# A change to a kernel

A Trainium2 kernel in raw Bass. Each change is traced through the code before it is run; then its result is given, and at the end why.

## The inputs

The reference program's inputs, by name, type and shape:

~~~text
x: float32 [16, 64, 128, 128]
L0_conv_spec_w1_r: float32 [64, 64, 16, 16]
L0_conv_spec_w1_i: float32 [64, 64, 16, 16]
L0_conv_spec_w2_r: float32 [64, 64, 16, 16]
L0_conv_spec_w2_i: float32 [64, 64, 16, 16]
L0_conv_conv_w: float32 [64, 64]
L0_conv_conv_b: float32 [64]
L0_conv_k1_base: float32 [64, 64]
L0_conv_k1_spline: float32 [64, 64, 8]
L0_conv_k1_scaler: float32 [64, 64]
L0_conv_k2_base: float32 [64, 64]
L0_conv_k2_spline: float32 [64, 64, 8]
L0_conv_k2_scaler: float32 [64, 64]
~~~

## The kernel

This version passes the check below. Parts that the changes do not touch are left out, as marked.

~~~python
from contextlib import ExitStack
import numpy as np
import concourse.bass as bass
from concourse import mybir
F32 = mybir.dt.float32
ALU = mybir.AluOpType
ACT = mybir.ActivationFunctionType
AX = mybir.AxisListType
P = 128
B, C, H, W = 16, 64, 128, 128
G = 32
CG = C // G
MODES = 16
EPS = 1e-5
ORDER, GRID = 3, 5
KNOT = 2.0 / GRID
NB = GRID + ORDER
EDGE = (NB + ORDER) * KNOT / 2
KNOTS = [(k + 0.5) * KNOT for k in range(NB // 2 + 1)]
NK = len(KNOTS)
F_SILU, F_BELOW, F_CUBES, F_SQUARE, F_CUBE = 0, 1, 2, 2 + 2 * NK, 3 + 2 * NK
NF = 4 + 2 * NK
PAD = ORDER + 1
NS = MODES + 1
NU = 2 * MODES + 1
CH_GRP = 8
N_GRP = C // CH_GRP
SH = MODES // 2
PLACES = SH + 1
MIX_O = 16
MIX_Q = MODES // 2
PAIRS = B // 2
TN = 1024
TH = TN // W
TILES_PAIR = H * W // TN
TILES = PAIRS * TILES_PAIR
MM = 512
RING = 2
HH = TH // 2
ROW_GRP = 4
HG = TH // ROW_GRP
GW = HG * W
WIDE_FROM = 2 * PAIRS + 3
# ... lines 44 to 59 left out
    inv_h = np.stack([np.stack([np.cos(ai), np.sin(ai)], 1), np.stack([-np.sin(ai), np.cos(ai)], 1)], 1)
    inv_h = inv_h.reshape(MODES, 2, 2, 2, H).transpose(0, 2, 1, 3, 4).reshape(4 * MODES, 2, H)
    weight = np.where(ky == 0, 1.0, 2.0)[:, None] / (H * W)
    inv_w = np.concatenate([weight * c.T, -weight * s.T], 0)
    inv_w4 = np.concatenate([inv_w] * 4, 0)
# ... lines 65 to 71 left out
def build(nc, x, w1_r, w1_i, w2_r, w2_i, conv_w, conv_b, k1_base, k1_spline, k1_scaler,
          k2_base, k2_spline, k2_scaler, dft_h, dft_w, inv_h, inv_w, inv_w4, pick, ident, out):
    modes_dram = nc.dram_tensor("modes_scratch", [MODES, 2, 2, B, 2, MIX_Q * C], F32, kind="Internal").ap()
    rows_dram = nc.dram_tensor("rows_scratch", [B, H, 2 * MODES * C], F32, kind="Internal").ap()
    pair_dram = nc.dram_tensor("pair_scratch", [P, PAIRS, P + 2], F32, kind="Internal").ap()
    with ExitStack() as keep:
        def held(name, shape):
            return keep.enter_context(nc.sbuf_tensor(name, shape, F32))
        kan_b = [held(f"kan_b{l}", [P, 1]) for l in range(2)]
        turned_w = held("turned_w", [P, NF + 1, 2, C])
        kan_w = [turned_w[:, 0:NF, l, :] for l in range(2)]
        conv_two = turned_w[:, NF, 0, :]
        conv_bias = held("conv_bias", [P, 1])
        inv_w_sb = held("inv_w_sb", [P, 2, W])
        first_half(nc, locals())
        x_ring = held("x_ring", [P, RING, TN])
        rows_t = held("rows_t", [P, 2, HH, C])
        pair_t = [held(f"pair_t{p}", [P, P + 2]) for p in range(2)]
        x_loaded = keep.enter_context(nc.semaphore("x_loaded"))
        rows_loaded = keep.enter_context(nc.semaphore("rows_loaded"))
        second_half(nc, locals())
def first_half(nc, t):
    with ExitStack() as ctx:
        def sb(name, shape):
            return ctx.enter_context(nc.sbuf_tensor(name, shape, F32))
        modes = sb("modes", [P, PLACES, 2, 2 * MODES, B])
        stats = sb("stats", [P, B, G, 6])
        big = sb("big", [P, 4, C * W])
        rs_own = sb("rs_own", [P, 2, B])
        rs_neg = sb("rs_neg", [P, 2, B])
        pick_sb = sb("pick_sb", [P, G])
        mix_loaded = [[ctx.enter_context(nc.semaphore(f"mix_loaded{g}{part}")) for part in range(2)] for g in range(2)]
        t = dict(t, modes=modes, stats=stats, big=big, rs_own=rs_own, rs_neg=rs_neg, pick_sb=pick_sb,
                 mix_loaded=mix_loaded)
        forward(nc, t)
        statistics_and_mix(nc, t)
def load_mix_weights(sp, t, dst, g, part, o_first, o_end):
    src = ((t["w1_r"], t["w1_i"]), (t["w2_r"], t["w2_i"]))[g][part]
    for o0 in range(o_first, o_end, MIX_O):
        for half in range(2):
            x0 = SH * (half if g == 0 else 1 - half)
            sp.dma_start(dst[half * C:(half + 1) * C, o0:o0 + MIX_O, :, :],
                         src[:, o0:o0 + MIX_O, x0:x0 + SH, :]).then_inc(t["mix_loaded"][g][part], 16)
def place(j):
    if isinstance(j, int):
        return j // TILES_PAIR, j % TILES_PAIR, j % RING, j % 2
    return (j >> 4) & (PAIRS - 1), j & (TILES_PAIR - 1), j & (RING - 1), j & 1
def tile_in_dram(a, pair, k):
    v = a.rearrange("(p i) c (t h) w -> p (i c) t (h w)", i=2, h=TH)
    return v[bass.ds(pair, 1), :, bass.ds(k, 1), :].rearrange("p c t n -> (p c) (t n)")
def load_tile(sp, t, where, own, wide):
    load_x(sp, t, where, own)
    if wide:
        load_rows_wide(sp, t, where)
    else:
        load_rows(sp, t, where)
def load_rows_wide(sp, t, where):
    pair, k, slot, par = where
    rows_in = t["rows_dram"].rearrange("(p i) (t g e) (q o) -> p i t e g q o", i=2, g=ROW_GRP, e=HG, o=C)
    wide = t["rows_t"][:].rearrange("p a h o -> p a (h o)")
    for e in range(HG):
        for i in range(2):
            at = (e * 2 + i) * C
            dst = wide[:, bass.ds(par, 1), at:at + C].rearrange("p a o -> p (a o)")
            src = rows_in[bass.ds(pair, 1), i, bass.ds(k, 1), e].rearrange("p t g q o -> (p t g) q o")
            sp.dma_start(dst, src).then_inc(t["rows_loaded"], 16)
def load_x(sp, t, where, own):
    pair, k, slot, par = where
    sp.dma_start(t["pair_t"][own][:], t["pair_dram"][:, bass.ds(pair, 1), :].rearrange("p a k -> p (a k)"))\
      .then_inc(t["x_loaded"], 16)
    x_in = t["x"].rearrange("(p i) c (t n h) w -> p t n c i (h w)", i=2, n=2, h=HH)
    for n in range(2):
        dst = t["x_ring"][n * C:(n + 1) * C, bass.ds(slot, 1), :].rearrange("c a (i m) -> c (a i) m", i=2)
        sp.dma_start(dst, x_in[bass.ds(pair, 1), bass.ds(k, 1), n].rearrange("p t c i m -> (p t c) i m"))\
          .then_inc(t["x_loaded"], 16)
def load_rows(sp, t, where):
    pair, k, slot, par = where
    rows_in = t["rows_dram"].rearrange("(p i) (t n h) (q o) -> p i t n q h o", i=2, n=2, h=HH, o=C)
    for n in range(2):
        for i in range(2):
            at = n * C + i * 2 * MODES
            dst = t["rows_t"][at:at + 2 * MODES, bass.ds(par, 1), :, :].rearrange("q a h o -> q (a h) o")
            sp.dma_start(dst, rows_in[bass.ds(pair, 1), i, bass.ds(k, 1), n].rearrange("p t q h o -> (p t q) h o"))\
              .then_inc(t["rows_loaded"], 16)
def spline_weights(nc, dve, w, worked):
    links = [0]
    def link(ins):
        links[0] += 1
        ins.then_inc(worked, 1)
        dve.wait_ge(worked, links[0])
# ... lines 162 to 203 left out
def forward(nc, t):
    modes, stats, big = t["modes"], t["stats"], t["big"]
    with ExitStack() as ctx:
        def sb(name, shape):
            return ctx.enter_context(nc.sbuf_tensor(name, shape, F32))
        def sem(name):
            return ctx.enter_context(nc.semaphore(name))
        HALF = CH_GRP // 2
# ... lines 212 to 214 left out
        def early(*shape):
            n = int(np.prod(shape))
            part = big[:, 2, taken[0]:taken[0] + n]
            taken[0] += n
            assert taken[0] <= C * W
            return part if len(shape) == 1 else part.rearrange("p (a b) -> p a b", b=shape[1])
        wide = NB + 2 * PAD
        kan = {"spline": early(C, NB), "scaler": early(C), "padded": early(C, wide), "both": early(NK, C),
               "inner": early(4, C), "sums": early(2, C), "mats": early(NF + 1, C), "bias": early(1)}
        kan["diff"] = [early(C, wide - 1 - k) for k in range(PAD)]
        flat = [sb(f"flat{i}", [P, HALF, W]) for i in range(2)]
        freq = sb("freq", [P, 2, NU, C])
        dft_h_sb = sb("dft_h_sb", [P, 2, C])
        dft_w_sb = sb("dft_w_sb", [P, 2, 4 * MODES])
        eye = sb("eye_all", [P, P])
        along_h = [ctx.enter_context(nc.psum_tensor(f"along_h{i}", [P, HALF, W], F32)) for i in range(4)]
        turned = [ctx.enter_context(nc.psum_tensor(f"planes{i}", [P, HALF, P], F32)) for i in range(2)]
        along_w = ctx.enter_context(nc.psum_tensor("along_w", [P, PLACES, 2, 2 * MODES], F32))
        weights_ps = [turned[i][:].rearrange("p f (l o) -> p f l o", l=2) for i in range(2)]
        TURNS = [(f, min(f + 4, NF + 1)) for f in range(0, NF + 1, 4)]
        img_loaded = [[sem(f"img_loaded{p}{k}") for k in range(N_GRP)] for p in range(2)]
        tables_loaded = sem("tables_loaded")
        along_h_done, flat_ready = sem("along_h_done"), sem("flat_ready")
# ... lines 238 to 240 left out
        natural_loaded, consts_loaded, padded_clear = sem("natural_loaded"), sem("consts_loaded"), sem("padded_clear")
# ... lines 242 to 244 left out
        block = ctx.enter_context(nc.Block())
        def chunk(k):
            return slice(k * HALF, (k + 1) * HALF)
        @block.sync
        def _(sp):
            def load(par, b, k):
                src = t["x"][bass.ds(b, 1)].rearrange("a (g r) (h t) w -> (r h) (a g) (t w)", r=2, t=2)
                sp.dma_start(img[:, par, chunk(k), :, :].rearrange("p g t w -> p g (t w)"),
                             src[:, chunk(k), :]).then_inc(img_loaded[par][k], 16)
            sp.dma_start(dft_h_sb[:], t["dft_h"]).then_inc(tables_loaded, 16)
            load(0, 0, 0)
            sp.dma_start(eye[:], t["ident"]).then_inc(tables_loaded, 16)
            sp.dma_start(dft_w_sb[:], t["dft_w"]).then_inc(tables_loaded, 16)
            for l, (b_, s_, c_) in enumerate(((t["k1_base"], t["k1_spline"], t["k1_scaler"]),
                                              (t["k2_base"], t["k2_spline"], t["k2_scaler"]))):
                own = slice(l * C, (l + 1) * C)
                sp.dma_start(kan["spline"][own], s_).then_inc(natural_loaded, 16)
                sp.dma_start(kan["scaler"][own], c_).then_inc(natural_loaded, 16)
                sp.dma_start(kan["mats"][own, F_SILU, :], b_).then_inc(natural_loaded, 16)
                sp.dma_start(kan["mats"][own, NF, :], t["conv_w"]).then_inc(natural_loaded, 16)
            for k in range(1, N_GRP):
                load(0, 0, k)
            for k in range(N_GRP):
                load(1, 1, k)
            for d in range(2):
                sp.dma_start(t["conv_bias"][d * C:(d + 1) * C, :],
                             t["conv_b"].rearrange("(c a) -> c a", a=1)).then_inc(consts_loaded, 16)
            sp.dma_start(t["inv_w_sb"][:], t["inv_w"]).then_inc(consts_loaded, 16)
            sp.dma_start(t["pick_sb"][:], t["pick"]).then_inc(consts_loaded, 16)
            sp.wait_ge(mats_ready, 1)
            for l in range(2):
                for d in range(2):
                    sp.dma_start(t["kan_b"][l][d * C:(d + 1) * C, :],
                                 kan["bias"][l * C:(l + 1) * C]).then_inc(consts_loaded, 16)
            def next_image(b2, par):
                for k in range(N_GRP):
                    sp.wait_ge(along_h_done, N_GRP * b2 + (N_GRP // 2 * (par - 2) + k // 2 + 1))
                    sp.sem_inc(seen_by_sp, 1)
                    sp.wait_ge(stats_ready, 2 * N_GRP * b2 + (N_GRP * (par - 2) + k + 1))
                    sp.sem_inc(seen_by_sp, 1)
                    load(par, 2 * b2 + par, k)
            with sp.Fori(1, B // 2) as b2:
                for par in range(2):
                    next_image(b2, par)
            sp.wait_ge(consts_loaded, 128)
            sp.wait_ge(weights_turned, len(TURNS))
            load_mix_weights(sp, t, weights[:, 2], 0, 0, 0, C)
            load_mix_weights(sp, t, weights[:, 3], 0, 1, 0, C // 2)
        @block.vector
        def _(dve):
            def keep(b):
                dve.wait_ge(along_w_done, b + 3)
                for s0, s1 in ((0, SH), (SH, PLACES)):
                    ins = nc.vector.tensor_copy(
                        modes[:, s0:s1, :, :, bass.ds(b, 1)].rearrange("p s g m b -> p (s g m) b"),
                        along_w[:, s0:s1, :, :].rearrange("p s g (m b) -> p (s g m) b", b=1))
                ins.then_inc(modes_kept, 1)
            def image(b, b2, par):
                for k in range(N_GRP):
                    dve.wait_ge(img_loaded[par][k], 16 * (b2 + 1))
                    for g in range(k * HALF, (k + 1) * HALF):
                        ins = nc.vector.bn_stats(stats[:, bass.ds(b, 1), g, :],
                                                 img[:, par, g, :, :].rearrange("p t w -> p (t w)"))
                    ins.then_inc(stats_ready, 1)
            nc.vector.memset(kan["padded"], 0.0).then_inc(padded_clear, 1)
            dve.wait_ge(padded_clear, 1)
            dve.wait_ge(natural_loaded, 128)
            spline_weights(nc, dve, kan, worked)
            dve.sem_inc(mats_ready, 1)
            image(0, 0, 0)
            with dve.Fori(0, B // 2 - 1) as b2:
                image(2 * b2 + 1, b2, 1)
                keep(2 * b2)
                image(2 * b2 + 2, b2 + 1, 0)
                keep(2 * b2 + 1)
            image(B - 1, B // 2 - 1, 1)
            keep(B - 2)
            keep(B - 1)
        @block.tensor
        def _(pe):
            def h(b, b2, par, k):
                for q in range(2):
                    pe.wait_ge(img_loaded[par][2 * k + q], 16 * (b2 + 1))
                pe.wait_ge(flat_ready, N_GRP * b + (2 * k + 2))
                pe.sem_inc(seen_by_pe, 1)
                for rows2 in range(2):
# ... lines 331 to 338 left out
            def turn(b, k):
                pe.wait_ge(flat_ready, N_GRP * b + (k + 5))
                pe.wait_ge(freq_ready, N_GRP * b + (k + 1))
                for c in range(HALF):
                    ins = nc.tensor.transpose(turned[k % 2][:, c, :], flat[k % 2][:, c, :], eye[:])
                ins.then_inc(turned_done, 1)
# ... lines 345 to 358 left out
            def image(b, b2, par, before=True):
                h(b, b2, par, 0)
                for k in range(1, N_GRP // 2):
                    h(b, b2, par, k)
                    turn(b, 2 * k - 2)
                    turn(b, 2 * k - 1)
                if before:
                    w(b - 1, 1 - par)
                turn(b, N_GRP - 2)
                turn(b, N_GRP - 1)
# ... lines 369 to 375 left out
            for n, (f0, f1) in enumerate(TURNS):
# ... lines 377 to 383 left out
                ins.then_inc(weights_turned, 1)
            pe.wait_ge(weights_kept, len(TURNS))
            with pe.Fori(0, B // 2 - 1) as b2:
                image(2 * b2 + 1, b2, 1)
                image(2 * b2 + 2, b2 + 1, 0)
            image(B - 1, B // 2 - 1, 1)
            w(B - 1, 1)
        @block.scalar
        def _(act):
            def flatten(b, k):
                act.wait_ge(along_h_done, N_GRP // 2 * b + (k // 2 + 1))
                act.wait_ge(turned_done, N_GRP * b + (k + 1))
                nc.scalar.activation(flat[k % 2][:], along_h[k % 4][:], ACT.Copy).then_inc(flat_ready, 1)
            def order(b, par, k):
                act.wait_ge(turned_done, N_GRP * b + (k + 3))
                act.wait_ge(along_w_done, b + 1)
                dst = freq[:, par, :, :].rearrange("w u (k q g r) -> w k r u q g", q=2, g=HALF, r=2)[:, k // 2, k % 2]
                src = turned[k % 2][:].rearrange("w g (q u) -> w u q g", q=2)[:, 0:NU]
                nc.scalar.activation(dst, src, ACT.Copy).then_inc(freq_ready, 1)
            def image(b, par):
                flatten(b, 0)
                for k in range(1, N_GRP):
                    flatten(b, k)
                    order(b, par, k - 1)
                order(b, par, N_GRP - 1)
            act.sem_inc(flat_ready, 4)
            act.sem_inc(freq_ready, 2)
            image(0, 0)
            for n, (f0, f1) in enumerate(TURNS):
                act.wait_ge(weights_turned, n + 1)
                nc.scalar.activation(t["turned_w"][:, f0:f1, :, :], weights_ps[n % 2][:, 0:f1 - f0, :, :],
                                     ACT.Copy).then_inc(weights_kept, 1)
            image(1, 1)
            with act.Fori(1, B // 2) as b2:
                for par in range(2):
                    image(2 * b2 + par, par)
def statistics_and_mix(nc, t):
    modes, stats, modes_dram, rs_own, rs_neg, big, pick_sb = (
        t[n] for n in ("modes", "stats", "modes_dram", "rs_own", "rs_neg", "big", "pick_sb"))
    conv_two, conv_bias = t["conv_two"], t["conv_bias"]
    with ExitStack() as ctx:
        def sb(name, shape):
            return ctx.enter_context(nc.sbuf_tensor(name, shape, F32))
        def sem(name):
            return ctx.enter_context(nc.semaphore(name))
        mean_all = sb("mean_all", [P, 1])
        avg = sb("avg", [P, P])
        avg_sq = sb("avg_sq", [P, P])
        mean_bg = sb("mean_bg", [P, B, G])
        dev_or_pairs = sb("dev_or_pairs", [P, max(2 * B * G, PAIRS * (P + 2))])
        dev = dev_or_pairs[:, 0:2 * B * G].rearrange("p (e b g) -> p e b g", e=2, b=B)
        pair_all = dev_or_pairs[:, 0:PAIRS * (P + 2)].rearrange("p (a k) -> p a k", k=P + 2)
        dev_sq = sb("dev_sq", [P, 2, B, G])
        picked = sb("picked", [P, 2, B, G])
        var = sb("var", [P, B])
        root = sb("root", [P, B])
# ... lines 440 to 445 left out
        ps = [ctx.enter_context(nc.psum_tensor(f"mix_ps{x}", [P, MIX_Q * C], F32)) for x in range(SH)]
# ... lines 447 to 451 left out
        rm_ready, bias_done, rs_clear = sem("rm_ready"), sem("bias_done"), sem("rs_clear")
        pair_made, pair_stored = sem("pair_made"), sem("pair_stored")
        parts = big[:].rearrange("p i (o x k) -> p i o x k", x=SH, k=MODES)
        mix_w = [[parts[:, 2], parts[:, 3]], [parts[:, 0], parts[:, 1]]]
        NRM = MODES * 2 * 2 * B
        spare = stats[:].rearrange("p b g k -> p (b g k)")
        normed = [spare[:, u * NRM:(u + 1) * NRM].rearrange("p (k f h b) -> p k f h b", f=2, h=2, b=B) for u in range(2)]
        mixed = [sb(f"mixed{u}", [P, MIX_Q * C]) for u in range(2)]
        normed_ready, mix_done, mix_kept = sem("normed_ready"), sem("mix_done"), sem("mix_kept")
        stored = [sem(f"mix_stored{u}") for u in range(2)]
        block = ctx.enter_context(nc.Block())
        @block.sync
        def _(sp):
            load_mix_weights(sp, t, mix_w[0][1], 0, 1, C // 2, C)
            for part in range(2):
                load_mix_weights(sp, t, mix_w[1][part], 1, part, 0, C)
            sp.wait_ge(pair_made, B + 1)
            sp.dma_start(t["pair_dram"], pair_all).then_inc(pair_stored, 16)
            sp.wait_ge(pair_stored, 16)
        @block.tensor
        def _(pe):
            pe.wait_ge(set_up, 2)
            for eo in range(2):
                ins = nc.tensor.matmul(ps_mean[:], avg[:], stats[:, :, :, 3 * eo + 1], start=(eo == 0), stop=(eo == 1))
            ins.then_inc(mean_done, 1)
            pe.wait_ge(dev_ready, 1)
            for eo in range(2):
                nc.tensor.matmul(ps_var[:], avg_sq[:], stats[:, :, :, 3 * eo + 2], start=(eo == 0), stop=False)
            for eo in range(2):
                ins = nc.tensor.matmul(ps_var[:], avg_sq[:], dev_sq[:, eo], start=False, stop=(eo == 1))
            ins.then_inc(var_done, 1)
            pe.wait_ge(rm_ready, 1)
            for i in range(2):
                rows = slice(i * C, (i + 1) * C)
                ins = nc.tensor.matmul(ps_bias[i][rows, :], conv_two[rows], pair_rm[rows, :], start=True, stop=True,
                                       tile_position=(i * C, i * C))
            ins.then_inc(bias_done, 1)
            pe.sem_inc(mix_done, 2)
            for g in range(2):
                for part in range(2):
                    pe.wait_ge(t["mix_loaded"][g][part], 32 * (C // MIX_O))
                    for x in range(SH):
                        u = x % 2
                        pe.wait_ge(normed_ready, 2 * SH * g + SH * part + x + 1)
                        if g == 1 and part == 0:
                            pe.wait_ge(mix_kept, x + 1)
                        for at in range(MIX_Q):
                            for col in range(2):
                                ky = col * MIX_Q + at
                                ins = nc.tensor.matmul(
                                    ps[x][col * C:(col + 1) * C, at * C:(at + 1) * C],
                                    normed[u][:, ky, :, :, :].rearrange("p f h b -> p (f h b)"), mix_w[g][part][:, :, x, ky],
                                    start=(part == 0 and at == 0), stop=(part == 1), skip_group_check=True,
                                    tile_position=(0, col * C))
                        ins.then_inc(mix_done, 1)
        @block.scalar
        def _(act):
            act.wait_ge(var_ready, 1)
            nc.scalar.activation(root[:], var[:], ACT.Sqrt).then_inc(root_ready, 1)
            for g in range(2):
                for x in range(SH):
                    u, n = x % 2, SH * g + x
                    act.wait_ge(mix_done, 2 * SH * g + SH + x + 3)
                    if n >= 2:
                        act.wait_ge(stored[u], 32 * (n // 2))
                    nc.scalar.activation(mixed[u][:], ps[x][:], ACT.Copy).then_inc(mix_kept, 1)
                    act.wait_ge(mix_kept, n + 1)
                    for col in range(2):
                        nc.scalar.dma_start(modes_dram[n, :, :, :, col, :].rearrange("r h b f -> (r h b) f"),
                                            mixed[u][col * C:(col + 1) * C, :]).then_inc(stored[u], 16)
            for u in range(2):
                act.wait_ge(stored[u], 32 * SH)
        @block.vector
        def _(dve):
            links = [0]
            def link(ins):
                links[0] += 1
                ins.then_inc(chain, 1)
                dve.wait_ge(chain, links[0])
            nc.vector.memset(rs_own[:], 0.0).then_inc(rs_clear, 1)
            nc.vector.memset(rs_neg[:], 0.0).then_inc(rs_clear, 1)
            nc.vector.memset(avg[:], 0.5 / P).then_inc(set_up, 1)
            nc.vector.memset(avg_sq[:], 1.0 / (CG * H * W)).then_inc(set_up, 1)
# ... lines 535 to 541 left out
            def pick_own(k, src, dst):
                link(nc.vector.tensor_tensor(picked[:, k], src[:], pick_sb[:].unsqueeze(1).to_broadcast([P, B, G]),
                                             ALU.mult))
                link(nc.vector.tensor_reduce(dst[:], picked[:, k], AX.X, ALU.add))
# ... lines 546 to 563 left out
            for i in range(2):
                rows = slice(i * C, (i + 1) * C)
                link(nc.vector.tensor_scalar(pair_all[rows, :, P], ps_bias[i][rows, :], -1.0, conv_bias[rows, 0:1],
                                             ALU.mult, ALU.add))
            nc.vector.tensor_scalar(pair_all[:, :, P + 1], pair_all[:, :, P], EDGE, None, ALU.add).then_inc(pair_made, 1)
            for half in range(2):
                own = slice(half * C, (half + 1) * C)
# ... lines 571 to 575 left out
            for g in range(2):
                for pass_ in range(2):
                    with dve.Fori(0, SH // 2) as x2:
                        for u in range(2):
                            place_ = 2 * x2 + u if g == 0 else x2 * -2 + (SH - u)
                            dve.wait_ge(mix_done, 2 * x2 + (2 * SH * g + SH * pass_ + u + 1))
                            here = modes[:, bass.ds(place_, 1), g, :, :].rearrange("p s (k r) b -> p (s k) r b", r=2)
                            takes = ((0, rs_own), (1, rs_own)) if pass_ == 0 else ((1, rs_neg), (0, rs_own))
# ... lines 584 to 588 left out
                    if g == 0 and pass_ == 0:
                        for b in range(B):
                            nc.vector.tensor_scalar(pair_all[:, b // 2, b % 2 * C:(b % 2 + 1) * C], conv_two,
                                                    rs_c[:, b:b + 1], None, ALU.mult).then_inc(pair_made, 1)
def second_half(nc, t):
    x, out, kan_w, kan_b, inv_w_sb, pair_t = (
        t[n] for n in ("x", "out", "kan_w", "kan_b", "inv_w_sb", "pair_t"))
    x_ring, rows, x_loaded, rows_loaded = (t[n] for n in ("x_ring", "rows_t", "x_loaded", "rows_loaded"))
    modes_dram, rows_dram = t["modes_dram"], t["rows_dram"]
    with ExitStack() as ctx:
        def sb(name, shape):
            return ctx.enter_context(nc.sbuf_tensor(name, shape, F32))
        def ps(name):
            return ctx.enter_context(nc.psum_tensor(name, [P, TN], F32))
        def sem(name):
            return ctx.enter_context(nc.semaphore(name))
        above = [sb(f"above{l}", [P, TN]) for l in range(2)]
        below = [sb(f"below{l}", [P, TN]) for l in range(2)]
        S = [sb(f"S{l}", [P, TN]) for l in range(2)]
# ... lines 608 to 616 left out
        y_banks = ctx.enter_context(nc.psum_tensor("y_banks", [P, ROW_GRP * MM], F32))
        y_ps, inv_ps = y_banks[:, 0:TN], y_banks[:, TN:2 * TN]
        l1_ps, l2_ps = ps("l1_ps"), ps("l2_ps")
        K = 4 * MODES
        BANKS = 2 * MODES * C // MM
        FIRST_ROWS = 2 * TH
        inv_h_sb = sb("inv_h_sb", [2 * K, 2, H])
        spec = [sb(f"spec{p}", [2 * K, MODES * C]) for p in range(2)]
        rows_out = [[sb(f"rows{p}{u}", [H, 2 * MODES * C]) for u in range(2)] for p in range(2)]
        inv_h_loaded, first_rows_stored = sem("inv_h_loaded"), sem("first_rows_stored")
        spec_loaded = [sem(f"spec_loaded{p}") for p in range(2)]
        rows_done = [sem(f"rows_done{u}") for u in range(2)]
        rows_kept = [sem(f"rows_kept{u}") for u in range(2)]
        rows_stored = [[sem(f"rows_stored{p}{u}") for u in range(2)] for p in range(2)]
        def inv_bank(n, u):
            wide = (inv_ps, l2_ps, l1_ps, y_ps)[n] if n < BANKS else inv_ps
            return wide[:, u * MM:(u + 1) * MM]
        def l1_of(like):
            return inv_ps if like == 1 else l1_ps
        def round_of(i, like, pos):
            n = BANKS + 2 * (i - 2) + pos if isinstance(i, int) and i >= 2 else None
            return n if n is not None and n < BANKS * PAIRS else None
        def keep_round(eng, n, u, copy):
            pair, k = n // BANKS, n % BANKS
            if k == 0 and pair >= 2:
                eng.wait_ge(rows_stored[pair % 2][u], 16 * (pair // 2))
            eng.wait_ge(rows_done[u], n + 1)
            copy(rows_out[pair % 2][u][:, k * MM:(k + 1) * MM], inv_bank(n, u)).then_inc(rows_kept[u], 1)
        inv_w4_sb = sb("inv_w4_sb", [P, W])
        inv_w4_loaded = sem("inv_w4_loaded")
        def y_src(like):
            if like < WIDE_FROM:
                return y_ps
            return y_banks[:].rearrange("p (g m) -> p g m", m=MM)[:, :, 0:GW]
        def as_groups(a, like):
            return a[:] if like < WIDE_FROM else a[:].rearrange("p (g m) -> p g m", m=GW)
# ... lines 653 to 664 left out
        USES = NK + 1
# ... lines 666 to 669 left out
        first, last = -1, TILES - 1
        LOOP0, LOOP1 = 2 + 2 * PAIRS, TILES - 4
        assert (LOOP1 - LOOP0) % 2 == 0
        def steps(eng, body):
            for i in range(first, LOOP0):
                body(i, i)
            with eng.Fori(0, (LOOP1 - LOOP0) // 2) as turn:
                for u in range(2):
                    body(2 * turn + (LOOP0 + u), LOOP0 + u)
            for i in range(LOOP1, last + 1):
                body(i, i)
        def work(i, like):
            return [(0, i + 1, like + 1)] * (like < last) + [(1, i, like)] * (like >= 0)
        def following(i, like, layer):
            if layer == 0 and like >= 0:
                return 1, i, like, False
            if layer == 0:
                return 0, i + 2, like + 2, True
            if like + 2 <= last:
                return 0, i + 2, like + 2, False
            if like + 1 <= last:
                return 1, i + 1, like + 1, True
            return None
        def tile_of(ring, j):
            slot = j % RING if isinstance(j, int) else j & (RING - 1)
            return ring[:, slot, :] if isinstance(slot, int) else ring[:, bass.ds(slot, 1), :].rearrange("p a n -> p (a n)")
        block = ctx.enter_context(nc.Block())
        @block.sync
        def _(sp):
            def store(where):
                sp.dma_start(tile_in_dram(out, *where[:2]), act_out[:]).then_inc(out_stored, 16)
            def load_spec(pair):
                for u in range(2):
                    sp.dma_start(spec[pair % 2][u * K:(u + 1) * K, :],
                                 modes_dram[:, :, :, 2 * pair + u].rearrange("s r h l f -> (s r h) (l f)"))\
                      .then_inc(spec_loaded[pair % 2], 16)
            def store_rows(pair, u, h0, h1, stored):
                sp.dma_start(rows_dram[2 * pair + u, h0:h1, :], rows_out[pair % 2][u][h0:h1, :]).then_inc(stored, 16)
            load_spec(0)
            sp.dma_start(inv_w4_sb[:], t["inv_w4"]).then_inc(inv_w4_loaded, 16)
            for u in range(2):
                sp.dma_start(inv_h_sb[u * K:(u + 1) * K], t["inv_h"]).then_inc(inv_h_loaded, 16)
            load_x(sp, t, place(0), 0)
            load_spec(1)
            sp.wait_ge(x_loaded, 48)
            load_x(sp, t, place(1), 1)
            for u in range(2):
                sp.wait_ge(rows_kept[u], BANKS)
                store_rows(0, u, 0, FIRST_ROWS, first_rows_stored)
            load_spec(2)
            sp.wait_ge(first_rows_stored, 32)
            load_rows(sp, t, place(0))
            for u in range(2):
                store_rows(0, u, FIRST_ROWS, H, rows_stored[0][u])
            sp.wait_ge(rows_loaded, 64)
            load_rows(sp, t, place(1))
            AHEAD = 4
            for j in range(2, 2 * PAIRS + AHEAD + 1):
                if j == 2 or j % TILES_PAIR == 0:
                    pair = j // TILES_PAIR
                    for u in range(2):
                        sp.wait_ge(rows_stored[pair % 2][u], 16 * (pair // 2 + 1))
                sp.wait_ge(y_done, j)
# ... lines 733 to 746 left out
            LOOPED = 2 * PAIRS + AHEAD + 1
            assert (TILES - 1 - LOOPED) % 2 == 0
            def turn_over(j, own):
                loaded, stored = place(j), place(j - AHEAD)
                sp.wait_ge(y_done, j)
                sp.sem_inc(seen_by_sp, 1)
                load_tile(sp, t, loaded, own, True)
                sp.wait_ge(x_added, 16 * (j - (AHEAD - 1)))
                sp.sem_inc(seen_by_sp, 1)
                store(stored)
# ... lines 757 to 767 left out
        @block.gpsimd
        def _(pool):
            with pool.Fori(0, TILES - 1) as j:
                pool.wait_ge(gelu_ready, j + 1)
                pool.sem_inc(seen_by_pool, 1)
                pool.dma_start(act_out[:], tile_in_dram(x, *place(j)[:2]), accum_op=ALU.add).then_inc(x_added, 16)
        @block.vector
        def _(dve):
            def cubes(layer, tile, like, q):
                dve.wait_ge(offset_ready[layer], NK * tile + (q + 1))
                before = (1, tile - 2, like - 2) if layer == 0 else (0, tile + 1, like + 1)
                if like == 1 and layer == 0:
                    before = (0, tile - 1, like - 1)
                if like == last and layer == 1:
                    before = (1, tile - 1, like - 1)
                if before[2] >= 0:
                    dve.wait_ge(used[before[0]], USES * before[1] + (q + 1))
                for side, distance in enumerate((below, above)):
                    nc.vector.scalar_tensor_tensor(out=cube[q][side][:], in0=distance[layer][:],
                                                   scalar=EDGE - KNOTS[q], in1=offset[layer][q][:], op0=ALU.min,
                                                   op1=ALU.mult).then_inc(cube_ready[layer], 1)
                return before
            def cube_of_x(layer, tile, like, before):
                dve.wait_ge(square_ready[layer], tile + 1)
                if before[2] >= 0:
                    dve.wait_ge(used[before[0]], USES * before[1] + USES)
                nc.vector.scalar_tensor_tensor(out=inner_cube[:], in0=below[layer][:], scalar=EDGE, in1=square[layer][:],
                                               op0=ALU.subtract, op1=ALU.mult).then_inc(cube_ready[layer], 1)
            def step(i, like):
                for pos, (layer, tile, like_) in enumerate(work(i, like)):
                    for q in range(NK):
                        before = cubes(layer, tile, like_, q)
                        if q == 3:
                            n = round_of(i, like, pos - 1) if pos else round_of(i - 1, like - 1, 1)
                            if n is not None:
                                keep_round(dve, n, 1, nc.vector.tensor_copy)
                    cube_of_x(layer, tile, like_, before)
            nc.vector.tensor_scalar(l1_shift[:], kan_b[0][:], EDGE, None, ALU.add).then_inc(shift_ready, 1)
            for n in range(BANKS):
                keep_round(dve, n, 1, nc.vector.tensor_copy)
            steps(dve, step)
            dve.wait_ge(last_x_loaded, 16)
            dve.wait_ge(gelu_ready, TILES)
            nc.vector.tensor_tensor(act_out[:], act_out[:], last_x[:], ALU.add).then_inc(last_x_added, 1)
        @block.scalar
        def _(act):
            def take(layer, tile, par, like):
                if layer == 0:
                    act.wait_ge(y_done, tile + 1)
                    src, shift, bias = y_src(like), pair_t[par][:, P + 1:P + 2], pair_t[par][:, P:P + 1]
                else:
                    act.wait_ge(used[0], USES * tile + USES)
                    src, shift, bias = l1_of(like)[:], l1_shift[:, 0:1], kan_b[0][:, 0:1]
                def to(a):
                    return as_groups(a, like if layer == 0 else 0)
                if like >= 1:
                    act.wait_ge(cube_ready[layer], (2 * NK + 1) * tile)
                nc.scalar.activation(to(above[layer]), src, ACT.Relu, bias=shift).then_inc(above_ready[layer], 1)
                if like >= 1:
                    act.wait_ge(used[layer], USES * tile - (USES - 1))
                nc.scalar.activation(to(S[layer]), src, ACT.Silu, bias=bias).then_inc(S_ready[layer], 1)
            def squares(layer, tile, like):
                act.wait_ge(above_ready[layer], tile + 1)
                nc.scalar.activation(below[layer][:], above[layer][:], ACT.Relu, bias=2 * EDGE,
                                     scale=-1.0).then_inc(below_ready[layer], 1)
                act.wait_ge(below_ready[layer], tile + 1)
                nc.scalar.activation(size[layer][:], below[layer][:], ACT.Abs, bias=EDGE,
                                     scale=-1.0).then_inc(size_ready[layer], 1)
                act.wait_ge(size_ready[layer], tile + 1)
                for q in range(NK):
                    nc.scalar.activation(offset[layer][q][:], size[layer][:], ACT.Square,
                                         bias=-KNOTS[q]).then_inc(offset_ready[layer], 1)
                nc.scalar.activation(square[layer][:], size[layer][:], ACT.Square).then_inc(square_ready[layer], 1)
                if like >= 1:
                    act.wait_ge(used[layer], USES * tile)
                nc.scalar.activation(bowl[layer][:], size[layer][:], ACT.Square,
                                     bias=-2 * EDGE).then_inc(bowl_ready[layer], 1)
            def gelu(j, like):
                act.wait_ge(used[1], USES * j + USES)
                if like >= 1:
                    act.wait_ge(out_stored, 16 * j)
                nc.scalar.activation(act_out[:], l2_ps[:], ACT.Gelu, bias=kan_b[1][:, 0:1]).then_inc(gelu_ready, 1)
            def copy(dst, src):
                return nc.scalar.activation(dst, src, ACT.Copy)
            def step(i, like):
                for pos, (layer, tile, like_) in enumerate(work(i, like)):
                    n = round_of(i, like, pos - 1) if pos else round_of(i - 1, like - 1, 1)
                    if n is not None:
                        keep_round(act, n, 0, copy)
                    after = following(i, like, layer)
                    if after:
                        take(after[0], after[1], after[2] % 2, after[2])
                    if layer == 0 and like >= 1:
                        gelu(i - 1, like - 1)
                    if after:
                        squares(*after[:3])
                if like == last:
                    gelu(last - 1, last - 1)
                    gelu(last, last)
            for n in range(BANKS):
                keep_round(act, n, 0, copy)
            act.wait_ge(shift_ready, 1)
            take(0, 0, 0, 0)
            squares(0, 0, 0)
            steps(act, step)
        @block.tensor
        def _(pe):
            def y(j, par, like):
                pe.wait_ge(x_loaded, 48 * (j + 1))
                pe.wait_ge(rows_loaded, 64 * (j + 1))
                if not isinstance(j, int) or j > 0:
                    pe.wait_ge(S_ready[0], j)
                pe.sem_inc(seen, 1)
                src = tile_of(x_ring, j)
                if like + 2 < WIDE_FROM:
                    ins = y_by_halves(src, par)
                else:
                    ins = y_by_quarters(src, par, like + 2)
                ins.then_inc(y_done, 1)
# ... lines 887 to 902 left out
            def y_by_quarters(src, par, like):
                if like == WIDE_FROM:
                    pe.wait_ge(inv_w4_loaded, 16)
                    for u in range(2):
                        pe.wait_ge(rows_kept[u], BANKS * PAIRS)
# ... lines 908 to 924 left out
            def product(dst, layer, f, src):
                pe.sem_inc(seen, 1)
                for n in range(TN // MM):
                    for r in range(2):
                        rows_, cols = slice(r * C, (r + 1) * C), slice(n * C, (n + 1) * C)
                        ins = nc.tensor.matmul(dst[cols, r * MM:(r + 1) * MM], kan_w[layer][rows_, f, :],
                                               src[rows_, n * MM:(n + 1) * MM], start=(f == 0), stop=(f == NF - 1),
                                               tile_position=(r * C, n * C))
                return ins
            def inverse_round(n):
                pair, k = n // BANKS, n % BANKS
                if k == 0:
                    pe.wait_ge(spec_loaded[pair % 2], 32 * (pair // 2 + 1))
                part, cols = k // (BANKS // 2), k % (BANKS // 2) * MM
                for u in range(2):
                    if pair > 0:
                        pe.wait_ge(rows_kept[u], n)
                    own = slice(u * K, (u + 1) * K)
                    nc.tensor.matmul(inv_bank(n, u), inv_h_sb[own, part, :], spec[pair % 2][own, cols:cols + MM],
                                     start=True, stop=True, tile_position=(u * K, 0)).then_inc(rows_done[u], 1)
            def step(i, like):
# ... lines 946 to 963 left out
                        if q == 1 and n is not None:
                            inverse_round(n)
                    pe.wait_ge(bowl_ready[layer], tile + 1)
                    product(dst, layer, F_SQUARE, bowl[layer])
                    pe.wait_ge(cube_ready[layer], (2 * NK + 1) * tile + (2 * NK + 1))
                    product(dst, layer, F_CUBE, inner_cube).then_inc(used[layer], 1)
            pe.wait_ge(inv_h_loaded, 32)
            for n in range(BANKS):
                inverse_round(n)
            y(0, 0, -2)
            steps(pe, step)
_INS = ["x", "spec_w1_r", "spec_w1_i", "spec_w2_r", "spec_w2_i", "conv_w", "conv_b", "k1_base", "k1_spline",
        "k1_scaler", "k2_base", "k2_spline", "k2_scaler"]
def kernel(**inputs):
# ... lines 978 to 983 left out
    for name in _INS:
        a = _np.ascontiguousarray(inputs[name if name == "x" else f"L0_conv_{name}"])
        arrays[f"in_{name}_dram"] = a
        args.append(nc.dram_tensor(f"in_{name}_dram", a.shape, _mybir.dt.from_np(a.dtype), kind="ExternalInput").ap())
    for name, a in tables().items():
        arrays[f"{name}_dram"] = a
        args.append(nc.dram_tensor(f"{name}_dram", a.shape, _mybir.dt.from_np(a.dtype), kind="ExternalInput").ap())
    out = nc.dram_tensor("out_0_dram", (B, C, H, W), _mybir.dt.float32, kind="ExternalOutput").ap()
# ... lines 992 to 995 left out
~~~

## The check

Each version is built for the chip and then run in the instruction-level simulator with its race detector on. The run must end, and the outputs must be finite and agree with the reference within bounds. A version can fail by a data race, a semaphore race, a deadlock, NaN or inf, wrong values, a read of memory that it has not written, or a refusal by the build. The simulator fills memory that was never written with NaN and refuses most reads of bytes that still belong to an earlier tile. The race detector takes semaphore waits and drains, with what follows from them, as order. Queue order serves between TensorE's matmuls and transposes, except in the row-tile case below; on another engine it does not order a compute instruction's write after an earlier compute instruction's read, whatever the distance. It also counts as data races, when nothing orders them, two engines on one PSUM bank and 32-partition quadrant, reads included; two matmuls from different row tiles of one tiling mode into one bank and quadrant; and two Pool instructions in which different Q7 cores both read or both write the same 16 partitions, the cores being counted from each operand's start partition. A wait on an engine's compute instruction covers its earlier compute instructions. Most reads of SBUF or PSUM bytes last written under another tensor's name are refused, padding included.

## Change 1, to the kernel above

~~~diff
--- before.py
+++ after.py
@@ -29,6 +29,7 @@
 PLACES = SH + 1
 MIX_O = 16
 MIX_Q = MODES // 2
+KEPT = 4
 PAIRS = B // 2
 TN = 1024
 TH = TN // W
@@ -83,6 +84,9 @@
         conv_two = turned_w[:, NF, 0, :]
         conv_bias = held("conv_bias", [P, 1])
         inv_w_sb = held("inv_w_sb", [P, 2, W])
+        inv_h_sb = held("inv_h_sb", [P, 2, H])
+        flat_or_spec = held("flat_or_spec", [P, MODES * C])
+        first_spec_loaded = keep.enter_context(nc.semaphore("first_spec_loaded"))
         first_half(nc, locals())
         x_ring = held("x_ring", [P, RING, TN])
         rows_t = held("rows_t", [P, 2, HH, C])
@@ -97,11 +101,9 @@
         modes = sb("modes", [P, PLACES, 2, 2 * MODES, B])
         stats = sb("stats", [P, B, G, 6])
         big = sb("big", [P, 4, C * W])
-        rs_own = sb("rs_own", [P, 2, B])
-        rs_neg = sb("rs_neg", [P, 2, B])
         pick_sb = sb("pick_sb", [P, G])
         mix_loaded = [[ctx.enter_context(nc.semaphore(f"mix_loaded{g}{part}")) for part in range(2)] for g in range(2)]
-        t = dict(t, modes=modes, stats=stats, big=big, rs_own=rs_own, rs_neg=rs_neg, pick_sb=pick_sb,
+        t = dict(t, modes=modes, stats=stats, big=big, pick_sb=pick_sb,
                  mix_loaded=mix_loaded)
         forward(nc, t)
         statistics_and_mix(nc, t)
@@ -222,7 +224,7 @@
         kan = {"spline": early(C, NB), "scaler": early(C), "padded": early(C, wide), "both": early(NK, C),
                "inner": early(4, C), "sums": early(2, C), "mats": early(NF + 1, C), "bias": early(1)}
         kan["diff"] = [early(C, wide - 1 - k) for k in range(PAD)]
-        flat = [sb(f"flat{i}", [P, HALF, W]) for i in range(2)]
+        flat = [t["flat_or_spec"][:, i * HALF * W:(i + 1) * HALF * W].rearrange("p (f w) -> p f w", w=W) for i in range(2)]
         freq = sb("freq", [P, 2, NU, C])
         dft_h_sb = sb("dft_h_sb", [P, 2, C])
         dft_w_sb = sb("dft_w_sb", [P, 2, 4 * MODES])
@@ -271,6 +273,8 @@
                              t["conv_b"].rearrange("(c a) -> c a", a=1)).then_inc(consts_loaded, 16)
             sp.dma_start(t["inv_w_sb"][:], t["inv_w"]).then_inc(consts_loaded, 16)
             sp.dma_start(t["pick_sb"][:], t["pick"]).then_inc(consts_loaded, 16)
+            for u in range(2):
+                sp.dma_start(t["inv_h_sb"][u * C:(u + 1) * C], t["inv_h"]).then_inc(consts_loaded, 16)
             sp.wait_ge(mats_ready, 1)
             for l in range(2):
                 for d in range(2):
@@ -286,7 +290,7 @@
             with sp.Fori(1, B // 2) as b2:
                 for par in range(2):
                     next_image(b2, par)
-            sp.wait_ge(consts_loaded, 128)
+            sp.wait_ge(consts_loaded, 160)
             sp.wait_ge(weights_turned, len(TURNS))
             load_mix_weights(sp, t, weights[:, 2], 0, 0, 0, C)
             load_mix_weights(sp, t, weights[:, 3], 0, 1, 0, C // 2)
@@ -393,7 +397,7 @@
             def flatten(b, k):
                 act.wait_ge(along_h_done, N_GRP // 2 * b + (k // 2 + 1))
                 act.wait_ge(turned_done, N_GRP * b + (k + 1))
-                nc.scalar.activation(flat[k % 2][:], along_h[k % 4][:], ACT.Copy).then_inc(flat_ready, 1)
+                nc.scalar.activation(flat[k % 2], along_h[k % 4][:], ACT.Copy).then_inc(flat_ready, 1)
             def order(b, par, k):
                 act.wait_ge(turned_done, N_GRP * b + (k + 3))
                 act.wait_ge(along_w_done, b + 1)
@@ -418,14 +422,15 @@
                 for par in range(2):
                     image(2 * b2 + par, par)
 def statistics_and_mix(nc, t):
-    modes, stats, modes_dram, rs_own, rs_neg, big, pick_sb = (
-        t[n] for n in ("modes", "stats", "modes_dram", "rs_own", "rs_neg", "big", "pick_sb"))
+    modes, stats, modes_dram, big, pick_sb = (t[n] for n in ("modes", "stats", "modes_dram", "big", "pick_sb"))
     conv_two, conv_bias = t["conv_two"], t["conv_bias"]
     with ExitStack() as ctx:
         def sb(name, shape):
             return ctx.enter_context(nc.sbuf_tensor(name, shape, F32))
         def sem(name):
             return ctx.enter_context(nc.semaphore(name))
+        rs_own = sb("rs_own", [P, 2, B])
+        rs_neg = sb("rs_neg", [P, 2, B])
         mean_all = sb("mean_all", [P, 1])
         avg = sb("avg", [P, P])
         avg_sq = sb("avg_sq", [P, P])
@@ -456,18 +461,31 @@
         NRM = MODES * 2 * 2 * B
         spare = stats[:].rearrange("p b g k -> p (b g k)")
         normed = [spare[:, u * NRM:(u + 1) * NRM].rearrange("p (k f h b) -> p k f h b", f=2, h=2, b=B) for u in range(2)]
-        mixed = [sb(f"mixed{u}", [P, MIX_Q * C]) for u in range(2)]
+        over = [a[:].rearrange("p e b g -> p (e b g)") for a in (dev_sq, picked)]
+        mixed = [over[u // 2][:, u % 2 * MIX_Q * C:(u % 2 + 1) * MIX_Q * C] for u in range(KEPT)]
         normed_ready, mix_done, mix_kept = sem("normed_ready"), sem("mix_done"), sem("mix_kept")
-        stored = [sem(f"mix_stored{u}") for u in range(2)]
+        stored = [sem(f"mix_stored{u}") for u in range(KEPT)]
         block = ctx.enter_context(nc.Block())
         @block.sync
         def _(sp):
             load_mix_weights(sp, t, mix_w[0][1], 0, 1, C // 2, C)
             for part in range(2):
                 load_mix_weights(sp, t, mix_w[1][part], 1, part, 0, C)
-            sp.wait_ge(pair_made, B + 1)
-            sp.dma_start(t["pair_dram"], pair_all).then_inc(pair_stored, 16)
-            sp.wait_ge(pair_stored, 16)
+            spec = t["flat_or_spec"]
+            first = 0
+            for end in (SH, 2 * SH - 2, 2 * SH):
+                for u in range(KEPT):
+                    sp.wait_ge(stored[u], 32 * len(range(u, end, KEPT)))
+                for u in range(2):
+                    sp.dma_start(spec[u * C + 4 * first:u * C + 4 * end, :],
+                                 modes_dram[first:end, :, :, u].rearrange("s r h l f -> (s r h) (l f)"))\
+                      .then_inc(t["first_spec_loaded"], 16)
+                first = end
+        @block.gpsimd
+        def _(pool):
+            pool.wait_ge(pair_made, B + 1)
+            pool.dma_start(t["pair_dram"], pair_all).then_inc(pair_stored, 16)
+            pool.wait_ge(pair_stored, 16)
         @block.tensor
         def _(pe):
             pe.wait_ge(set_up, 2)
@@ -510,17 +528,18 @@
             nc.scalar.activation(root[:], var[:], ACT.Sqrt).then_inc(root_ready, 1)
             for g in range(2):
                 for x in range(SH):
-                    u, n = x % 2, SH * g + x
+                    n = SH * g + x
+                    u = n % KEPT
                     act.wait_ge(mix_done, 2 * SH * g + SH + x + 3)
-                    if n >= 2:
-                        act.wait_ge(stored[u], 32 * (n // 2))
-                    nc.scalar.activation(mixed[u][:], ps[x][:], ACT.Copy).then_inc(mix_kept, 1)
+                    if n >= KEPT:
+                        act.wait_ge(stored[u], 32 * (n // KEPT))
+                    nc.scalar.activation(mixed[u], ps[x][:], ACT.Copy).then_inc(mix_kept, 1)
                     act.wait_ge(mix_kept, n + 1)
                     for col in range(2):
                         nc.scalar.dma_start(modes_dram[n, :, :, :, col, :].rearrange("r h b f -> (r h b) f"),
                                             mixed[u][col * C:(col + 1) * C, :]).then_inc(stored[u], 16)
-            for u in range(2):
-                act.wait_ge(stored[u], 32 * SH)
+            for u in range(KEPT):
+                act.wait_ge(stored[u], 32 * len(range(u, 2 * SH, KEPT)))
         @block.vector
         def _(dve):
             links = [0]
@@ -620,10 +639,10 @@
         K = 4 * MODES
         BANKS = 2 * MODES * C // MM
         FIRST_ROWS = 2 * TH
-        inv_h_sb = sb("inv_h_sb", [2 * K, 2, H])
-        spec = [sb(f"spec{p}", [2 * K, MODES * C]) for p in range(2)]
+        inv_h_sb = t["inv_h_sb"]
+        spec = [t["flat_or_spec"], sb("spec1", [2 * K, MODES * C])]
         rows_out = [[sb(f"rows{p}{u}", [H, 2 * MODES * C]) for u in range(2)] for p in range(2)]
-        inv_h_loaded, first_rows_stored = sem("inv_h_loaded"), sem("first_rows_stored")
+        first_rows_stored = sem("first_rows_stored")
         spec_loaded = [sem(f"spec_loaded{p}") for p in range(2)]
         rows_done = [sem(f"rows_done{u}") for u in range(2)]
         rows_kept = [sem(f"rows_kept{u}") for u in range(2)]
@@ -705,10 +724,6 @@
                       .then_inc(spec_loaded[pair % 2], 16)
             def store_rows(pair, u, h0, h1, stored):
                 sp.dma_start(rows_dram[2 * pair + u, h0:h1, :], rows_out[pair % 2][u][h0:h1, :]).then_inc(stored, 16)
-            load_spec(0)
-            sp.dma_start(inv_w4_sb[:], t["inv_w4"]).then_inc(inv_w4_loaded, 16)
-            for u in range(2):
-                sp.dma_start(inv_h_sb[u * K:(u + 1) * K], t["inv_h"]).then_inc(inv_h_loaded, 16)
             load_x(sp, t, place(0), 0)
             load_spec(1)
             sp.wait_ge(x_loaded, 48)
@@ -723,6 +738,7 @@
                 store_rows(0, u, FIRST_ROWS, H, rows_stored[0][u])
             sp.wait_ge(rows_loaded, 64)
             load_rows(sp, t, place(1))
+            sp.dma_start(inv_w4_sb[:], t["inv_w4"]).then_inc(inv_w4_loaded, 16)
             AHEAD = 4
             for j in range(2, 2 * PAIRS + AHEAD + 1):
                 if j == 2 or j % TILES_PAIR == 0:
@@ -933,8 +949,10 @@
                 return ins
             def inverse_round(n):
                 pair, k = n // BANKS, n % BANKS
-                if k == 0:
-                    pe.wait_ge(spec_loaded[pair % 2], 32 * (pair // 2 + 1))
+                if n == 0:
+                    pe.wait_ge(t["first_spec_loaded"], 32 * 3)
+                elif k == 0:
+                    pe.wait_ge(spec_loaded[pair % 2], 32 * (pair // 2 + pair % 2))
                 part, cols = k // (BANKS // 2), k % (BANKS // 2) * MM
                 for u in range(2):
                     if pair > 0:
@@ -967,7 +985,6 @@
                     product(dst, layer, F_SQUARE, bowl[layer])
                     pe.wait_ge(cube_ready[layer], (2 * NK + 1) * tile + (2 * NK + 1))
                     product(dst, layer, F_CUBE, inner_cube).then_inc(used[layer], 1)
-            pe.wait_ge(inv_h_loaded, 32)
             for n in range(BANKS):
                 inverse_round(n)
             y(0, 0, -2)
~~~

### Trace

1. Hunks in order.
   - `KEPT = 4` is new.
   - `build` holds `inv_h_sb` [128,2,128], `flat_or_spec` [128,1024] and `first_spec_loaded` throughout.
   - `rs_own` and `rs_neg` move from `first_half` to `statistics_and_mix`.
   - `flat[i]` becomes a view of `flat_or_spec`, and `flatten` drops its `[:]`.
   - `inv_h` is loaded in `forward` under `consts_loaded`, whose wait goes from 128 to 160.
   - `mixed` becomes four views over `dev_sq` and `picked`, and `stored` has four semaphores.
   - SP loads pair 0's spectrum in three stages; the `pair_dram` store moves to Pool.
   - ScalarE's copy loop uses `u = n % KEPT`.
   - `second_half` takes the held tensors, drops `load_spec(0)`, the `inv_h` loads and `inv_h_loaded`, moves the `inv_w4` load later, and changes the `spec_loaded` counts.

2. `consts_loaded`: two `conv_bias`, one `inv_w`, one `pick`, two `inv_h` and four `kan_b` loads make 10 × 16 = 160. The wait is for the total, so no subset meets it. `t["inv_h"]` is (64,2,128) and lands at partitions 0–63 and 64–127, as before with K = 64. SP's wait precedes the end of the forward block, the same route by which `inv_w_sb` reaches the second half. The removed `inv_h_loaded` wait is replaced by this.

3. Views of `flat_or_spec`: HALF*W = 4*128 = 512, so the two views cover 0–511 and 512–1023, exactly MODES*C = 1024 columns. Indexing `flat[k % 2][:, c, :]` gives [128,128] as before. All uses keep one tensor name, so the later spectrum is not a foreign-name read. PE's transposes reading `flat` lie in the forward block, and SP's spectrum DMAs lie in the following block, past its end.

4. Space in forward, bytes per partition.
   - Held: `turned_w` has NK = 5, NF = 14, so 15*2*64*4 = 7680. `inv_w_sb` 1024, `inv_h_sb` 1024, `flat_or_spec` 4096, and three [P,1] at up to 32 each, 96. Sum 13920.
   - `modes` 9*2*32*16*4 = 36864; `stats` 12288; `big` 131072; `pick_sb` 128. Running sum 194272.
   - `freq` 2*33*64*4 = 16896; three tables of 512 make 1536. Sum 212704.
   - 208 KiB, about the limit, is 212992, so 288 bytes remain at most. Lines 212–214 are left out, and the names they must supply (`img`, `weights`, `taken`) are consistent with views of `big` and, for `taken`, a counter of offsets into it. The growth is 1024 − 256 = 768. It fits on the printed lines, narrowly.

5. Space in the statistics block: 194272 + `rs_*` 256 + `mean_all` 32 + `avg` pair 1024 + `mean_bg` 2048 + `dev_or_pairs` 4160 + `dev_sq` and `picked` 8192 + `var`, `root` 128 = 210112. That leaves 2880 at most for lines 440–445, which are left out. Net growth is 5120 − 4096 = 1024. The total cannot be completed; nothing printed exceeds it.

6. `mixed` over `dev_sq` and `picked`: each is 2*16*32 = 1024 floats, holding two slices of 512, so u = 0,1 lie in `dev_sq` and 2,3 in `picked`. Can ScalarE overwrite `dev_sq` while PE's variance matmuls read it? The first copy waits `mix_done` >= 8+0+3 = 11; the first 2 come from `pe.sem_inc(mix_done, 2)`, so nine matmul groups are complete, all later than the `dev_sq` reads on PE. Can DVE still be reading `picked`? Its reduce is under `link`, and PE's groups wait for `normed_ready`, produced later by DVE. Both uses are over. Lines 546–563 are left out, but they stand before the normalising loop too.

7. `stored` by hand. n = 0..3 write u = 0..3 without a wait. n = 4 waits `stored[0]` >= 32, n = 8 waits 64, n = 15 waits `stored[3]` >= 96. The end waits are 32*4 = 128. Each copy adds two DMAs of 16, and the next pair on that semaphore starts only after the full previous count. DMA completion is counted by the full increment, as the Trainium skill's DMA page on the semaphore of 16 says, and no partial mix of later increments can reach an earlier threshold.

8. SP's staged waits. End 8: `len(range(u, 8, 4))` = 2, so 64 each, covering n = 0..7. End 14: u = 0,1 give 4 (128), u = 2,3 give 3 (96), covering n = 0..13. End 16: 128 each. Could the value 96 on `stored[2]` be met with n = 10 unfinished? n = 14 is issued only after ScalarE saw 96, so no. `modes_dram[first:end]` is thus written before being read.

9. Destination rows: stage 1 writes u*64+0..31, stage 2 u*64+32..55, stage 3 u*64+56..63. The source `(s r h) (l f)` has 4 rows per s and 2*512 = 1024 columns. Layout equals the old `load_spec(0)`. Six DMAs add 96 to `first_spec_loaded`, and the only wait is 32*3 = 96 on PE. No stage waits on PE's second half, so there is no cycle; the mix weights are issued before these waits.

10. The Pool store: `pair_made` receives one increment after column P+1 and B = 16 from `g == 0 and pass_ == 0`, total 17, equal to B + 1. Column P is covered by `link`. Pool then waits `pair_stored` 16 inside the block, so `load_x` on SP, in the next block, reads `pair_dram` after it. A plain SBUF-to-DRAM DMA on Pool is legal. DVE port locks may delay its descriptors, but no DVE instruction waits for them.

11. Second half. `load_spec(2)` rewrites `flat_or_spec`: SP has waited `rows_kept[u]` >= 4 for both u, each copy following `rows_done`, which follows PE's wait for 96. Reads by matmul and the earlier writes are both ordered. Counts: pair 1 waits 32*(0+1) = 32; pair 2, 32*(1+0) = 32; pair 3, 64; pair 4, 64; pair 7, 32*(3+1) = 128. Semaphore 0 now misses exactly one load, semaphore 1 none. Lines 733–746, with the later loads, are left out.

12. `inv_w4`: the load is issued before SP's long loop, and its reader waits `inv_w4_loaded` 16 at `WIDE_FROM` = 19. `load_rows(place(1))` before it waits for `rows_loaded` 64, already given by tile 0's four DMAs. PE reaches tile 19 well after.

13. Weighing: every moved load has a full-count wait or a block end before its first reader. The riskiest new access is SP's spectrum load into `flat_or_spec` in stages, closed by `sp.wait_ge(stored[u], 32 * len(range(u, end, KEPT)))` and PE's wait for 96. The reuse of `dev_sq` and `picked` is closed by the `mix_done` wait of 11. What remains is the thin margin of at most 288 bytes and small unseen allocations. The forecast is a pass.

Verdict before the run: it passes the check (chance of passing: 87 in 100).

### Result

The version passed the check. It also gave the right result on a Trainium2 chip.

## Why change 1 passed

A near version was refused by the build:

~~~text
AssertionError: ran out of SBUF while allocating tensor mixed1 (dt.float32[128, 512]); need 2048B, have 352B (base=228992, top=229344)
  line 90, in build: first_half(nc, locals())
  line 109, in first_half: statistics_and_mix(nc, t)
  line 464, in statistics_and_mix: mixed = [sb(f"mixed{u}", [P, MIX_Q * C]) for u in range(KEPT)]
  line 429, in sb: return ctx.enter_context(nc.sbuf_tensor(name, shape, F32))
~~~

From that version to this one:

~~~diff
--- before.py
+++ after.py
@@ -30,5 +30,5 @@
 MIX_O = 16
 MIX_Q = MODES // 2
-KEPT = 3
+KEPT = 4
 PAIRS = B // 2
 TN = 1024
@@ -462,5 +462,6 @@
         spare = stats[:].rearrange("p b g k -> p (b g k)")
         normed = [spare[:, u * NRM:(u + 1) * NRM].rearrange("p (k f h b) -> p k f h b", f=2, h=2, b=B) for u in range(2)]
-        mixed = [sb(f"mixed{u}", [P, MIX_Q * C]) for u in range(KEPT)]
+        over = [a[:].rearrange("p e b g -> p (e b g)") for a in (dev_sq, picked)]
+        mixed = [over[u // 2][:, u % 2 * MIX_Q * C:(u % 2 + 1) * MIX_Q * C] for u in range(KEPT)]
         normed_ready, mix_done, mix_kept = sem("normed_ready"), sem("mix_done"), sem("mix_kept")
         stored = [sem(f"mix_stored{u}") for u in range(KEPT)]
@@ -533,5 +534,5 @@
                     if n >= KEPT:
                         act.wait_ge(stored[u], 32 * (n // KEPT))
-                    nc.scalar.activation(mixed[u][:], ps[x][:], ACT.Copy).then_inc(mix_kept, 1)
+                    nc.scalar.activation(mixed[u], ps[x][:], ACT.Copy).then_inc(mix_kept, 1)
                     act.wait_ge(mix_kept, n + 1)
                     for col in range(2):
~~~

The change keeps `flat_or_spec` (4096 bytes per partition) and `inv_h_sb` (1024) allocated through the first half, where SBUF is almost full. In `forward` the `flat` views and the moved `rs_*` tensors win back 4352 of these 5120 bytes. In the statistics block 4096 are won back with `mixed = [over[u // 2][:, u % 2 * MIX_Q * C:(u % 2 + 1) * MIX_Q * C] for u in range(KEPT)]`, which allocates nothing. The near version used `sb(f"mixed{u}", ...)`. Its message gives base 228992 and top 229344, so 352 bytes were left for `mixed1`, which needs 2048. `mixed0` had already been allocated, so 2400 bytes were free before it, too few for two buffers. Two such buffers would not fit, so three could not either. The rule, that live tensors must fit below the allocator's top, comes from the message.

The views must also be free when ScalarE writes them. `dev_sq` and `picked` hold 1024 floats each, exactly two slices of 512. The first copy waits `2 * SH * g + SH + x + 3` = 11 on `mix_done`; 2 come from `pe.sem_inc(mix_done, 2)`, so nine matmul groups are complete, later than PE's reads of `dev_sq`. PE waited for `normed_ready`, which DVE gives later than its reduce of `picked`. Slot reuse is held by `act.wait_ge(stored[u], 32 * (n // KEPT))`.

The trace in hindsight. The forecast was right. Steps 5 and 6 decided it: the space sum without `mixed` buffers, and the order that frees `dev_sq` and `picked`. Step 4's "so 288 bytes remain" is at least 32 too many. The message's top is 229344, which is 229376 − 32; with the 16384-byte scratch below base, an inference, at most 256 remain. Step 13 repeats that margin, and step 5's "leaves 2880" is at least 32 too many in the same way: at most 2848, which is 2400 + 448. The growths of 768 and 1024 recount correctly. Step 5's 210112 fits the message: 2400 bytes were free before `mixed0`, so the unseen allocations take 448 at most on the same inference. The result settles the doubts about space in steps 4 and 5. Steps 4, 5, 6 and 11 rested partly on left-out lines. The other counts (160, 11, 17, 96, the `spec_loaded` values) hold.

To carry over. When a change holds a buffer across a phase that nearly fills SBUF, add up that phase in bytes. When the space is won back by views over scratch tensors, check that the last reader on each engine is ordered before the view's first write.
